# A change to a kernel

A Trainium2 kernel in raw Bass. Each change is traced through the code before it is run; then its result is given, and at the end why.

## The inputs

From the reference program:

~~~python
kernel_name = 'mk_early_fusion_d2_tok_img768_r4_771a0e'
~~~

The reference program's inputs, by name, type and shape:

~~~text
x: float32 [16, 3, 128, 128]
txt: float32 [16, 77, 192]
L0_tok_W_proj: float32 [768, 192]
L0_tok_ln1_g: float32 [768]
L0_tok_ln1_b: float32 [768]
L0_tok_ln2_g: float32 [192]
L0_tok_ln2_b: float32 [192]
L0_attn_W_qkv: float32 [192, 576]
L0_attn_b_qkv: float32 [576]
L0_attn_W_proj: float32 [192, 192]
L0_attn_b_proj: float32 [192]
L0_attn_W_gp: float32 [192, 49]
L0_attn_alpha: float32 [1]
L0_ffn_gumbel_weights: float32 [3]
L0_ffn_n1l_g: float32 [192]
L0_ffn_n1l_b: float32 [192]
L0_ffn_n1s_g: float32 [192]
L0_ffn_n1s_b: float32 [192]
L0_ffn_w_qkv: float32 [192, 576]
L0_ffn_w_proj: float32 [192, 192]
L0_ffn_b_proj: float32 [192]
L0_ffn_n2l_g: float32 [192]
L0_ffn_n2l_b: float32 [192]
L0_ffn_n2s_g: float32 [192]
L0_ffn_n2s_b: float32 [192]
L0_ffn_w_fc1: float32 [192, 768]
L0_ffn_b_fc1: float32 [768]
L0_ffn_w_fc2: float32 [768, 192]
L0_ffn_b_fc2: float32 [192]
L1_attn_wq: float32 [4, 192, 192]
L1_attn_wk: float32 [4, 192, 192]
L1_attn_wv: float32 [4, 192, 192]
L1_attn_wo: float32 [4, 192, 192]
L1_attn_w_gate: float32 [192, 768]
L1_attn_w_up: float32 [192, 768]
L1_ffn_in_weight: float32 [768, 192]
L1_ffn_in_bias: float32 [768]
L1_ffn_out_weight: float32 [768, 192]
~~~

## The kernel

This version passes the check below. Parts that the changes do not touch are left out, as marked.

~~~python
from contextlib import ExitStack
import concourse.bass as bass
from concourse import mybir
F32 = mybir.dt.float32
BF16 = mybir.dt.bfloat16
ALU = mybir.AluOpType
ACT = mybir.ActivationFunctionType
AX = mybir.AxisListType
P = 128
C = 192
C1 = C - P
B, SEQ, NPATCH = 16, 141, 64
SLOT = 144
NTOK = B * SLOT
# ... lines 15 to 17 left out
PK = PD // P
PT_TILES = B * NPATCH // P
HID = 768
HM = HID // P
NH, HD, HP = 12, 16, 32
HB = NH // 4
EXPERTS = 4
WIN = 64
GP = 49
NR, HC = 6, 96
UH = 3
UNITS = NH // UH + 1
TAIL = SEQ - HP
# ... lines 31 to 36 stand in the diff
    with ExitStack() as ctx:
        def sb(name, shape, dt=F32):
# ... lines 39 to 45 stand in the diff
        ident = sb("ident", [P, P])
        identb = sb("identb", [P, P], BF16)
        stats = sb("stats", [P, TILES, 6])
        mv = sb("mv", [P, TILES, 2])
        rstd = sb("rstd", [P, TILES])
        rstd2 = sb("rstd2", [P, TILES])
        veps = sb("veps", [P, TILES])
        tmp = sb("tmp", [P, TILES])
        nhalf = sb("nhalf", [P, TILES])
        vecs = sb("vecs", [P, 64])
        rows = sb("rows", [P, 5, C])
        LN2G, LN2B, BV0, B2L, B2S = range(5)
        V_LN1G, V_LN1B, V_BQ, V_BK, V_BP0, V_N1L, V_N1S, V_N2L, V_N2S, V_BPL, V_B1, V_FB, V_GUM, V_ALPHA, V_HEAD = \
# ... lines 59 to 62 left out
        XB = sb("XB", [P, 2, SEQ])
# ... lines 64 to 66 left out
        def phase_sem(names):
            phase_n[0] += 1
            got = [nc.alloc_semaphore(name=f"{x}_{phase_n[0]}") for x in names]
            open_sems.extend(got)
            return got
# ... lines 72 to 75 left out
        w_early, w_ffn, w_fold, w_exp, w_last = (sem(f"weights_{x}") for x in ("attention", "ffn", "fold", "experts", "last"))
        early = ctx.enter_context(ExitStack())
        def esb(name, shape):
            return early.enter_context(nc.sbuf_tensor(name, shape, F32))
# ... lines 80 to 83 left out
        tokw = tok.enter_context(nc.sbuf_tensor("tokw", [P, PK, C], F32))
        PAIRS = PT_TILES // 2
        s_p = phase_sem([f"patches_loaded{q}" for q in range(PAIRS)])
        s_w, = phase_sem(["tok_weights"])
        s_vec, s_const, s_zero, s_vstep = (sem(x) for x in ("vectors_loaded", "constants_ready", "zeroed", "vector_step"))
        with nc.Block() as block:
            @block.sync
            def _(sp):
                sp.dma_start(vecs[:, :], d["vecs"]).then_inc(s_vec, 16)
                sp.dma_start(tokw[:, :, :], d["tok_w"].rearrange("(k p) n -> p k n", p=P)).then_inc(s_w, 16)
                for q in range(PAIRS):
                    sp.dma_start(xp[:, 2 * q:2 * q + 2, :],
                                 d["patches"].rearrange("(t p) n -> p t n", p=P)[:, 2 * q:2 * q + 2, :]
                                 ).then_inc(s_p[q], 16)
            @block.scalar
            def _(act):
                act.dma_start(rows[:, :, :], d["rows"]).then_inc(s_vec, 16)
                act.wait_ge(s_vec, 32)
                nc.scalar.activation(alo[:, 0:1], vecs[:, V_ALPHA:V_ALPHA + 1], ACT.Exp, scale=-1.0)
            @block.gpsimd
            def _(pool):
                nc.gpsimd.memset(ident[:, :], 0.0).then_inc(s_zero, 1)
                pool.wait_ge(s_zero, 1)
                nc.gpsimd.affine_select(out=ident[:, :], in_=ident[:, :], compare_op=ALU.not_equal, fill=1.0,
                                        base=0, pattern=[[-1, P]], channel_multiplier=1).then_inc(s_const, 1)
            @block.vector
            def _(dve):
# ... lines 111 to 116 left out
                nc.vector.tensor_tensor(gs[:, 1:2], vecs[:, V_GUM:V_GUM + 1], vecs[:, V_GUM + 1:V_GUM + 2],
                                        ALU.add).then_inc(s_vstep, 1)
                dve.wait_ge(s_vstep, 2)
                nc.vector.tensor_tensor(gs[:, 2:3], gs[:, 1:2], vecs[:, V_GUM + 2:V_GUM + 3],
                                        ALU.add).then_inc(s_vstep, 1)
# ... lines 122 to 127 left out
        with nc.Block() as block:
            s_a, = phase_sem(["sigmoid_step"])
            @block.vector
            def _(dve):
                nc.vector.tensor_scalar(alo[:, 1:2], alo[:, 0:1], 1.0, None, ALU.add).then_inc(s_a, 1)
                dve.wait_ge(s_a, 1)
                nc.vector.reciprocal(alo[:, 2:3], alo[:, 1:2]).then_inc(s_a, 1)
                dve.wait_ge(s_a, 2)
                nc.vector.tensor_scalar(alo[:, 3:4], alo[:, 2:3], -1.0, 1.0, ALU.mult, ALU.add)
        with ExitStack() as ph:
            def psb(name, shape, dt=F32):
                return ph.enter_context(nc.sbuf_tensor(name, shape, dt))
# ... lines 140 to 252 left out
                    def transpose(t):
                        pe.wait_ge(s_nrm, t + 1)
                        if t >= 2:
                            pe.wait_ge(s_ev, 2 * t - 2)
                        for j in range(PK):
                            tr = nc.tensor.transpose(bank[2 * (t % 2) + j // 4][:, (j % 4) * P:(j % 4 + 1) * P],
                                                     xpn[t % 4][:, j * P:(j + 1) * P], ident[:, :])
                        tr.then_inc(s_tr, 1)
# ... lines 261 to 294 left out
        NG, RING = 6, 4
        def residual_norm(src, finish, save, twice, affine, beside=None):
# ... lines 297 to 304 left out
                    def _(sp):
                        if "sync" in beside:
                            beside["sync"](sp)
# ... lines 308 to 410 left out
        with ExitStack() as ph:
            def psb(name, shape, dt=F32):
                return ph.enter_context(nc.sbuf_tensor(name, shape, dt))
# ... lines 414 to 419 left out
            GW = psb("a0_GW", [P, 2, P])
            GT = psb("a0_GT", [GP, SEQ])
# ... lines 422 to 436 left out
                def _(sp):
                    load_samples(sp, s_xb, s_qkv, 0, B)
# ... lines 439 to 450 left out
                    def project_v(n):
                        for i, (t0, nt) in enumerate(QA_SEGS):
                            for c in range(2):
                                mm = nc.tensor.matmul(bank[2][0:nt, i * C:(i + 1) * C], XB[:, c, t0:t0 + nt],
                                                      wqkv[:, c, 2 * C:3 * C], start=(i == 0 and c == 0),
                                                      stop=(c == 1), skip_group_check=True)
                        mm.then_inc(s_qkv, 1)
# ... lines 458 to 566 left out
                    def evacuate_v(n):
                        dve.wait_ge(s_qkv, n + 1)
                        for i, (t0, nt) in enumerate(QA_SEGS):
                            nc.vector.tensor_tensor(V[0:nt, i, :], bank[2][0:nt, i * C:(i + 1) * C],
                                                    rows[0:nt, BV0, :], ALU.add).then_inc(s_v, 1)
# ... lines 572 to 634 left out
        def heads_attention(ph, cfg):
            def psb(name, shape, dt=F32):
                return ph.enter_context(nc.sbuf_tensor(f"{cfg['name']}_{name}", shape, dt))
# ... lines 638 to 643 left out
            Q = psb("Q", [HC, 2, SEQ])
            KH = psb("KH", [HC, NR, 2, SEQ])
            V = psb("V", [P, 2, NH, HP])
            W = psb("W", [P, ns, width])
            MX, SM, RS = (psb(x, [P, ns, UH]) for x in ("MX", "SM", "RS"))
            PT = psb("PT", [P, cfg["pt_rows"], NH, SEQ])
# ... lines 650 to 682 left out
            with nc.Block() as block:
# ... lines 684 to 761 left out
                        for x, (col, m0, rows_m) in enumerate(cfg["out_tiles"]):
# ... lines 763 to 798 left out
                def _(act):
# ... lines 800 to 805 left out
                    def evacuate_v(g):
                        act.wait_ge(s_vp, g + 2)
                        for i, (t0, n_t) in enumerate(kv):
                            nc.scalar.copy(V[0:n_t, i, :, 0:HD],
                                           bank[6][0:n_t, i * C:(i + 1) * C].rearrange("p (h d) -> p h d", h=NH)
                                           ).then_inc(s_v, 1)
                    def evacuate_weights(g, u):
                        for i, w0, nk, row in t_of[u]:
                            act.wait_ge(s_tr, g * nt + (i + 1))
                            if u < UNITS - 1:
                                dst = PT[0:nk, row, UH * u:UH * (u + 1), 0:P]
                                src = bank[i % 2][0:nk, 0:UH * P].rearrange("p (r q) -> p r q", r=UH)
                            else:
                                dst = PT[0:nk, row, :, P:SEQ]
                                src = bank[i % 2][0:nk, 0:NH * HP].rearrange("p (r q) -> p r q", r=NH)[:, :, P - TAIL:HP]
                            nc.scalar.copy(dst, src).then_inc(s_pt, 1)
                    def evacuate_attended(g):
                        act.wait_ge(s_pv, g + 1)
                        nc.scalar.copy(O[:, :, :], bank[7][:, 0:HB * SEQ]).then_inc(s_os, 1)
# ... lines 825 to 845 left out
                def _(dve):
# ... lines 847 to 849 left out
                    def evacuate_k(g):
                        dve.wait_ge(s_qkp, g + 1)
                        for dst, src, mask in key_planes(0):
                            nc.vector.tensor_scalar(dst, src, mask, None, ALU.mult).then_inc(s_qk, 1)
                    def sample(g, prev, k, following):
                        def shift(u):
                            dve.wait_ge(s_mx, g * ns + (u + 1))
                            nc.vector.tensor_tensor(unit(W[:, u, :], u), unit(bank[s_ring[u % 4]], u), per_query(MX, u),
                                                    ALU.subtract).then_inc(s_sub, 1)
                        def reciprocal(u):
                            dve.wait_ge(s_sm, g * ns + (u + 1))
                            nc.vector.reciprocal(RS[:, u, :], SM[:, u, :]).then_inc(s_rc, 1)
                        for u in range(ns):
                            dve.wait_ge(s_sc, g * ns + (u + 1))
                            nc.vector.tensor_reduce(MX[:, u, :], unit(bank[s_ring[u % 4]], u), AX.X, ALU.max
                                                    ).then_inc(s_mx, 1)
                            shift(u)
                        for u in range(ns):
                            dve.wait_ge(s_ex, g * ns + (u + 1))
# ... lines 869 to 881 left out
                def _(pool):
                    def sample(g, prev, k, following):
                        for u in range(ns):
                            pool.wait_ge(s_rc, g * ns + (u + 1))
                            x = unit(W[:, u, :], u)
                            nc.gpsimd.tensor_tensor(x, x, per_query(RS, u), ALU.mult).then_inc(s_nrm, 1)
# ... lines 888 to 890 left out
        with ExitStack() as ph:
            def psb(name, shape, dt=F32):
                return ph.enter_context(nc.sbuf_tensor(name, shape, dt))
            fqk, fv, fp = f_wqk, f_wv, f_wp
            fps = psb("f_wps", [P, HB, C])
            s_fs, = phase_sem(["elastic_weights"])
            FPS_PARTS = ((0, 0, P, ((0, 64, 2), (64, 96, 1), (96, C, 0))), (1, 0, 64, ((0, 96, 1), (96, C, 0))),
                         (1, 64, P, ((0, C, 0),)), (2, 0, P, ((0, C, 0),)))
            def scale_f(pool):
                n = 0
                for b, lo, hi, parts in FPS_PARTS:
                    for c0, c1, k in parts:
                        n += 1
                        nc.gpsimd.tensor_scalar(fps[lo:hi, b, c0:c1], fp[lo:hi, b, c0:c1], gs[lo:hi, k:k + 1], None,
                                                ALU.mult).then_inc(s_fs, 1)
                        pool.wait_ge(s_fs, n)
            def ready_f(pe, run):
                if run == 0:
# ... lines 909 to 911 left out
            def finish_f(g, run, psum, s_fin):
                for c, rows_c in CH:
                    bias = vecs[0:rows_c, V_BPL + c:V_BPL + c + 1] if run == 0 else bps[0:rows_c, c:c + 1]
                    nc.vector.tensor_scalar(AT[0:rows_c, c, ds(g * SLOT, SEQ)],
                                            psum[0:rows_c, c * SEQ:(c + 1) * SEQ], bias, None, ALU.add
                                            ).then_inc(s_fin, 1)
            heads_attention(ph, {
                "name": "f", "runs": 2, "count": B // 2, "w": [(fqk, fv, fp), (fqk, fv, fps)],
                "gpsimd": scale_f, "ready": ready_f, "first": lambda run: run * (B // 2),
                "finish": finish_f, "finish_ops": 2, "out_tiles": ((0, 0, P), (SEQ, P, C1)),
                "kv": list(QA_SEGS), "pt_rows": 2, "keys": [(0, SEQ)] * UNITS,
                "parts": [[(k0, nk, row) for row, (k0, nk) in enumerate(QA_SEGS)]] * UNITS,
                "ksegs": [(k0, nk, 0, SEQ, s) for s, (k0, nk) in enumerate(QA_SEGS)],
            })
        end_phase()
        early.close()
        def add_to_xn(i, psum, dve, s):
            nc.vector.tensor_tensor(XN[:, i, :], psum, XN[:, i, :], ALU.add).then_inc(s, 1)
# ... lines 930 to 939 stand in the diff
        m_w2a, m_w2b, m_w2c = (lsb(mlp, f"m_w2{x}", [P, HM, n]) for x, n in (("a", C), ("b", 96), ("c", 64)))
        s_wm = sem("elastic_mlp_weights")
# ... lines 942 to 952 stand in the diff
                nc.gpsimd.tensor_scalar(w[:, :, :], m_w2[:, :, 0:n], vecs[:, V_GUM + k:V_GUM + k + 1], None, ALU.mult
                                        ).then_inc(s_wm, 1)
        residual_norm(XN, add_to_xn, False, False, (V_N2L, V_N2S), {"sync": load_late, "gpsimd_after": scale_mlp})
        GT_ = 3 * P
        def feed_forward(tag, w1, w2s, hid, ready, b1, groups, k_rows, finish, store=None):
            nv = len(k_rows)
            units = nv * HM
            g0, g1 = groups
            (s_up, s_gl, s_dn, s_fn, s_x, s_store) = phase_sem([
                f"{tag}_hidden", f"{tag}_gelu", f"{tag}_down", f"{tag}_finished", f"{tag}_partial", f"{tag}_stored"])
            with nc.Block() as block:
                @block.tensor
                def _(pe):
                    for s_w, n_w in ready:
                        pe.wait_ge(s_w, n_w)
                    with pe.Fori(0, g1 - g0) as g:
                        for m in range(HM):
                            for v, rows_k in enumerate(k_rows):
# ... lines 971 to 974 left out
                                for x, (c, n) in enumerate(chunks):
                                    mm = nc.tensor.matmul(bank[u % 6][:, 0:GT_], w1[0:n, c, m * P:(m + 1) * P],
                                                          XT[0:n, c, ds((g + g0) * GT_, GT_)], start=(x == 0),
                                                          stop=(x == len(chunks) - 1))
                                mm.then_inc(s_up, 1)
                        pe.wait_ge(s_gl, (g + 1) * units + 6)
                        for j in range(3):
                            pe.wait_ge(s_fn, g * 3 + (1 if j < 2 else 2))
                            for m in range(HM):
                                for v, w in enumerate(w2s):
                                    n = w.shape[2]
                                    mm = nc.tensor.matmul(bank[6 + j % 2][:, 0:n], hid[:, m * nv + v, j * P:(j + 1) * P],
                                                          w[:, m, :], start=(m == 0 and v == 0),
                                                          stop=(m == HM - 1), skip_group_check=True)
                            mm.then_inc(s_dn, 1)
                @block.scalar
                def _(act):
                    act.sem_inc(s_gl, 6)
                    with act.Fori(0, g1 - g0) as g:
                        for m in range(HM):
                            for v in range(nv):
                                u = m * nv + v
                                act.wait_ge(s_up, g * units + u + 1)
                                nc.scalar.activation(hid[:, u, :], bank[u % 6][:, 0:GT_], ACT.Gelu,
                                                     bias=vecs[:, b1 + m:b1 + m + 1]).then_inc(s_gl, 1)
                @block.vector
                def _(dve):
                    dve.sem_inc(s_fn, 1)
                    with dve.Fori(0, g1 - g0) as g:
                        for j in range(3):
                            dve.wait_ge(s_dn, g * 3 + j + 1)
                            finish(dve, (g + g0) * 3 + j, g * 3 + j, bank[6 + j % 2][:, 0:C], s_x, s_fn)
                if store:
                    @block.sync
                    def _(sp):
                        with sp.Fori(0, g1 - g0) as g:
                            sp.wait_ge(s_fn, g * 3 + 4)
                            sp.dma_start(out.rearrange("(t p) n -> p t n", p=P)[:, ds((g + g0) * 3, 3), :],
                                         H[:, ds((g + g0) * 3, 3), :]).then_inc(s_store, 16)
                        sp.wait_ge(s_store, 16 * (g1 - g0))
        with ExitStack() as ph:
            def psb(name, shape, dt=F32):
                return ph.enter_context(nc.sbuf_tensor(name, shape, dt))
            hid = psb("m_hid", [P, 3 * HM, GT_])
            part = psb("m_part", [P, C])
            def finish_m(row):
                def finish(dve, tile, count, psum, s_x, s_fn):
                    h = H[:, ds(tile, 1), :].rearrange("p t n -> p (t n)")
                    x = XN[:, ds(tile, 1), :].rearrange("p t n -> p (t n)")
                    nc.vector.tensor_tensor(part[:, :], psum, x, ALU.add).then_inc(s_x, 1)
                    dve.wait_ge(s_x, count * 3 + 1)
                    nc.vector.tensor_tensor(part[:, :], part[:, :], rows[:, row, :], ALU.add).then_inc(s_x, 1)
                    dve.wait_ge(s_x, count * 3 + 2)
                    nc.vector.tensor_tensor(h, part[:, :], h, ALU.add).then_inc(s_x, 1)
                    dve.wait_ge(s_x, count * 3 + 3)
                    dve.sem_inc(s_fn, 1)
                return finish
            feed_forward("wide", m_w1, (m_w2,), hid, ((w_ffn, 32),), V_B1, (0, 3), (C,), finish_m(B2L))
            feed_forward("elastic", m_w1, (m_w2a, m_w2b, m_w2c), hid, ((s_wm, 3),), V_B1, (3, 6), (C, 96, 64),
                         finish_m(B2S))
        end_phase()
# ... lines 1036 to 1102 stand in the diff
            with nc.Block() as block:
                @block.scalar
                def _(act):
                    for g in range(PARTS):
                        cols = slice(g * part_n, (g + 1) * part_n)
                        nc.scalar.activation(AT[:, 0, cols], GU[:, 0, cols], ACT.Silu).then_inc(s_sl, 1)
                        nc.scalar.activation(AT[C1:P, 1, cols], GU[0:C1, 1, cols], ACT.Silu).then_inc(s_sl, 1)
                @block.vector
                def _(dve):
                    for g in range(PARTS):
                        cols = slice(g * part_n, (g + 1) * part_n)
                        dve.wait_ge(s_sl, g * 2 + 1)
                        nc.vector.tensor_tensor(AT[:, 0, cols], AT[:, 0, cols], GU[:, 2, cols], ALU.mult)
                        dve.wait_ge(s_sl, g * 2 + 2)
                        nc.vector.tensor_tensor(AT[0:C1, 1, cols], AT[C1:P, 1, cols], GU[C1:P, 1, cols], ALU.mult)
        end_phase()
        residual_norm(H, add_to_h, False, False, None)
        with ExitStack() as ph:
            def psb(name, shape, dt=F32):
                return ph.enter_context(nc.sbuf_tensor(name, shape, dt))
            hid = psb("l_hid", [P, HM, GT_])
            def finish_l(dve, tile, count, psum, s_x, s_fn):
                h = H[:, ds(tile, 1), :].rearrange("p t n -> p (t n)")
                nc.vector.tensor_tensor(h, psum, h, ALU.add).then_inc(s_fn, 1)
            feed_forward("last", g_w1, (g_w2,), hid, ((w_last, 32),), V_FB, (0, 6), (C,), finish_l, store=True)
# ... lines 1128 to 1141 left out
def lay_out(**inputs):
# ... lines 1143 to 1167 left out
    for r in range(NR):
        head[r * HD:(r + 1) * HD, r] = 1.0
        at = (96 + (r - 4) * HD) if r >= 4 else 64 + r * HD
# ... lines 1171 to 1198 left out
~~~

## The check

Each version is built for the chip and then run in the instruction-level simulator with its race detector on. The run must end, and the outputs must be finite and agree with the reference within bounds. A version can fail by a data race, a semaphore race, a deadlock, NaN or inf, wrong values, a read of memory that it has not written, or a refusal by the build. The simulator fills memory that was never written with NaN and refuses most reads of bytes that still belong to an earlier tile. The race detector takes semaphore waits and drains, with what follows from them, as order. Queue order serves between TensorE's matmuls and transposes, except in the row-tile case below; on another engine it does not order a compute instruction's write after an earlier compute instruction's read, whatever the distance. It also counts as data races, when nothing orders them, two engines on one PSUM bank and 32-partition quadrant, reads included; two matmuls from different row tiles of one tiling mode into one bank and quadrant; and two Pool instructions in which different Q7 cores both read or both write the same 16 partitions, the cores being counted from each operand's start partition. A wait on an engine's compute instruction covers its earlier compute instructions. Most reads of SBUF or PSUM bytes last written under another tensor's name are refused, padding included.

## Change 1, to the kernel above

~~~diff
--- before.py
+++ after.py
@@ -31,6 +31,9 @@
 CH = ((0, P), (1, C1))
 QA_SEGS = ((0, 71), (71, 70))
 NEG = -1e30
+QK_PIECES = ((0, 0, 96), (96, 256, 32), (128, 128, 96), (224, 320, 32),
+             (256, 288, 32), (288, 224, 32), (320, 352, 32), (352, 96, 32))
+SLOT_HEADS = tuple((2 * i, 2 * i + 1, (8, 10, 9, 11)[i])[x] for i in range(4) for x in range(3))
 def ds(a, n):
     return bass.ds(a, n)
 def fusion_kernel(nc: bass.Bass, d: dict, out: bass.AP):
@@ -39,7 +42,9 @@
             return ctx.enter_context(nc.sbuf_tensor(name, shape, dt))
         def sem(name):
             return ctx.enter_context(nc.semaphore(name))
-        bank = [ctx.enter_context(nc.psum_tensor(f"bank{i}", [P, 512], F32)) for i in range(8)]
+        banks = ctx.enter_context(nc.psum_tensor("banks", [P, 8, 512], F32))
+        bank = [banks[:, i, :] for i in range(8)]
+        pair23 = banks[:, 2:4, :]
         H = sb("H", [P, TILES, C])
         XN = sb("XN", [P, TILES, C])
         XT = sb("XT", [P, 2, NTOK])
@@ -930,10 +935,18 @@
         late = ctx.enter_context(ExitStack())
         def lsb(stack, name, shape):
             return stack.enter_context(nc.sbuf_tensor(name, shape, F32))
-        gu_w = lsb(late, "e_guw", [P, EXPERTS, HB, 2 * C])
+        gu_w0 = lsb(late, "e_guw0", [P, EXPERTS, 2 * C])
+        gu_w1 = lsb(late, "e_guw1", [P, EXPERTS // 2, 2 * C])
         ew = [(lsb(late, f"e_wqk{e}", [P, 2, 2 * C]), lsb(late, f"e_wv{e}", [P, 2, C])) for e in range(EXPERTS)]
+        KT, NKT = P - (WIN - 1), SEQ - P + WIN - 1
+        NT = SEQ - P
+        mask4 = late.enter_context(nc.sbuf_tensor("e_mask4", [P, 4, P], BF16))
+        maskt = late.enter_context(nc.sbuf_tensor("e_maskt", [NT, NKT], BF16))
+        headm = lsb(late, "e_headm", [P, 8])
+        parity = lsb(late, "e_parity", [P, 2])
+        s_mk = sem("expert_masks")
         fold = ctx.enter_context(ExitStack())
-        eo = lsb(fold, "e_o", [P, EXPERTS, 2 * HB * P])
+        eo = lsb(fold, "e_o", [P, EXPERTS, 2, C])
         eg = lsb(fold, "e_g", [P, EXPERTS, 2 * 2 * C])
         mlp = ctx.enter_context(ExitStack())
         m_w1, m_w2 = lsb(mlp, "m_w1", [P, 2, HID]), lsb(mlp, "m_w2", [P, HM, C])
@@ -942,11 +955,14 @@
         def load_late(sp):
             sp.dma_start(m_w1[:, :, :], d["f_w1"]).then_inc(w_ffn, 16)
             sp.dma_start(m_w2[:, :, :], d["f_w2"]).then_inc(w_ffn, 16)
-            sp.dma_start(eo[:, :, :], d["e_o"].rearrange("e p c n -> p e (c n)")).then_inc(w_fold, 16)
+            for e in range(EXPERTS):
+                sp.dma_start(eo[:, e, :, :].rearrange("p c (h x) -> p (c h) x", x=HD),
+                             d["e_o"][e].rearrange("p c (h x) -> p (c h) x", x=HP)[:, :, 0:HD]).then_inc(w_fold, 16)
             sp.dma_start(eg[:, :, :], d["e_gu"].rearrange("e p c n -> p e (c n)")).then_inc(w_fold, 16)
             for e in range(EXPERTS):
-                for dst, src in zip(ew[e], ("e_qk", "e_v")):
-                    sp.dma_start(dst[:, :, :], d[src][e]).then_inc(w_exp, 16)
+                for to, at, n in QK_PIECES:
+                    sp.dma_start(ew[e][0][:, :, to:to + n], d["e_qk"][e][:, :, at:at + n]).then_inc(w_exp, 16)
+                sp.dma_start(ew[e][1][:, :, :], d["e_v"][e]).then_inc(w_exp, 16)
         def scale_mlp(pool):
             pool.wait_ge(w_ffn, 32)
             for k, (w, n) in enumerate(((m_w2a, C), (m_w2b, 96), (m_w2c, 64))):
@@ -1036,67 +1052,362 @@
         mlp.close()
         s_f, s_c = phase_sem(["folded", "fold_evacuated"])
         def fold_products(pe):
-            pe.wait_ge(w_fold, 32)
+            pe.wait_ge(w_fold, 16 * (EXPERTS + 1))
             for e in range(EXPERTS):
-                for b in range(HB):
-                    u = e * HB + b
+                for b, rows_b in CH:
+                    u = e * 2 + b
                     if u >= 2:
                         pe.wait_ge(s_c, u - 1)
                     for c, n in CH:
-                        mm = nc.tensor.matmul(bank[6 + u % 2][:, 0:2 * C],
-                                              eo[0:n, e, c * HB * P + b * P:c * HB * P + (b + 1) * P],
+                        mm = nc.tensor.matmul(bank[6 + u % 2][0:rows_b, 0:2 * C],
+                                              eo[0:n, e, c, b * P:b * P + rows_b],
                                               eg[0:n, e, c * 2 * C:(c + 1) * 2 * C],
                                               start=(c == 0), stop=(c == 1))
                     mm.then_inc(s_f, 1)
         def fold_evacuate(act):
-            for u in range(EXPERTS * HB):
-                act.wait_ge(s_f, u + 1)
-                nc.scalar.copy(gu_w[:, u // HB, u % HB, :], bank[6 + u % 2][:, 0:2 * C]).then_inc(s_c, 1)
-        residual_norm(H, None, False, False, None, {"tensor": fold_products, "scalar": fold_evacuate})
+            for e in range(EXPERTS):
+                act.wait_ge(s_f, 2 * e + 1)
+                nc.scalar.copy(gu_w0[:, e, :], bank[6][:, 0:2 * C]).then_inc(s_c, 1)
+                act.wait_ge(s_f, 2 * e + 2)
+                lo = e % 2 * C1
+                nc.scalar.copy(gu_w1[lo:lo + C1, e // 2, :], bank[7][0:C1, 0:2 * C]).then_inc(s_c, 1)
+        def build_masks(pool):
+            n = 0
+            def select(buf, cond, fill, base, pattern, cm):
+                return nc.gpsimd.affine_select(out=buf, in_=buf, compare_op=cond, fill=fill, base=base,
+                                               pattern=pattern, channel_multiplier=cm)
+            nc.gpsimd.memset(mask4[:, :, :], 0.0).then_inc(s_mk, 1)
+            nc.gpsimd.memset(maskt[:, :], 0.0).then_inc(s_mk, 1)
+            nc.gpsimd.memset(headm[:, :], float(HD) ** -0.5).then_inc(s_mk, 1)
+            pool.wait_ge(s_mk, 3)
+            for i in range(4):
+                m = mask4[HP * i:HP * (i + 1), :, :]
+                select(m, ALU.is_ge, NEG, 0, [[HP, 4], [-1, P]], 1).then_inc(s_mk, 1)
+                pool.wait_ge(s_mk, 2 * i + 4)
+                select(m, ALU.is_ge, NEG, WIN - 1, [[-HP, 4], [1, P]], -1).then_inc(s_mk, 1)
+                pool.wait_ge(s_mk, 2 * i + 5)
+            select(maskt[:, :], ALU.is_ge, NEG, P - KT, [[-1, NKT]], 1).then_inc(s_mk, 1)
+            pool.wait_ge(s_mk, 12)
+            select(maskt[:, :], ALU.is_ge, NEG, WIN - 1 - (P - KT), [[1, NKT]], -1).then_inc(s_mk, 1)
+            select(headm[:, :], ALU.is_ge, 0.0, 0, [[-HD, 8]], 1).then_inc(s_mk, 1)
+            pool.wait_ge(s_mk, 14)
+            select(headm[:, :], ALU.is_ge, 0.0, HD - 1, [[HD, 8]], -1).then_inc(s_mk, 1)
+            pool.wait_ge(s_mk, 15)
+            nc.gpsimd.tensor_tensor(parity[:, :], headm[:, 0:2], headm[:, 2:4], ALU.add).then_inc(s_mk, 1)
+            for k in (4, 6):
+                pool.wait_ge(s_mk, 16 + (k - 4) // 2)
+                nc.gpsimd.tensor_tensor(parity[:, :], parity[:, :], headm[:, k:k + 2], ALU.add).then_inc(s_mk, 1)
+        MASKS_BUILT = 18
+        residual_norm(H, None, False, False, None, {"tensor": fold_products, "scalar": fold_evacuate,
+                                                     "gpsimd_after": build_masks})
         fold.close()
         g_w1, g_w2 = lsb(late, "l_w1", [P, 2, HID]), lsb(late, "l_w2", [P, HM, C])
         with ExitStack() as ph:
             def psb(name, shape, dt=F32):
                 return ph.enter_context(nc.sbuf_tensor(name, shape, dt))
             GU = psb("e_GU", [P, HB, NTOK])
-            KT, NKT = P - (WIN - 1), SEQ - P + WIN - 1
-            mka, mkb = psb("e_mka", [P, P], BF16), psb("e_mkb", [P, NKT], BF16)
-            s_m, = phase_sem(["masks"])
+            Qe = psb("e_Q", [P, 3, P])
+            Km = psb("e_K", [P, 2, SEQ])
+            BQ = psb("e_BQ", [P, 2, 8, NT])
+            MX = psb("e_MX", [P, 12])
+            MXT = psb("e_MXT", [P, 2])
+            W = [psb(f"e_W{i}", [P, 12, P]) for i in range(2)]
+            WT = [psb(f"e_WT{i}", [P, 2, NKT]) for i in range(2)]
+            SM, RS = ([psb(f"e_{x}{i}", [P, 12]) for i in range(2)] for x in ("SM", "RS"))
+            SMT, RST = ([psb(f"e_{x}{i}", [P, 2]) for i in range(2)] for x in ("SMT", "RST"))
+            PT = psb("e_PT", [P, 12, P])
+            PTT = psb("e_PTT", [NKT, 12, NT])
+            VP = [psb(f"e_V{i}", [P, 2, 12, HP]) for i in range(2)]
+            ON = psb("e_ON", [P, 2, SEQ])
+            REP = psb("e_REP", [NT, 8, NT], BF16)
+            N = B * EXPERTS
+            NTR = 8 * NT
+            S0 = 3 * P
+            SEGS = ((0, P), (KT, NKT))
+            O0 = 12 * NT
+            slot_of = {h: t for t, h in enumerate(SLOT_HEADS)}
+            (s_set, s_qkp, s_k, s_q, s_sc, s_st, s_mx, s_ex, s_rc, s_nm, s_tr, s_pa, s_pd, s_vp, s_v, s_pv, s_o,
+             s_gu, s_gc) = phase_sem([
+                "buffers_set", "qk_projected", "k_evacuated", "q_evacuated", "scores", "tail_scores", "maxima",
+                "exponentials", "reciprocals", "normalised", "weights_transposed", "weights_evacuated_act",
+                "weights_evacuated_dve", "v_projected", "v_evacuated", "attended", "attended_evacuated",
+                "out_projected", "out_copied"])
+            def tokens(n):
+                return n // EXPERTS * SLOT
+            def tail_rows(buf):
+                return buf[0:NTR]
             with nc.Block() as block:
+                @block.sync
+                def _(sp):
+                    sp.dma_start(g_w1[:, :, :], d["g_w1"]).then_inc(w_last, 16)
+                    sp.dma_start(g_w2[:, :, :], d["g_w2"]).then_inc(w_last, 16)
+                @block.tensor
+                def _(pe):
+                    def project_qk(n):
+                        if n:
+                            pe.wait_ge(s_v, 2 * n - 2)
+                        w, t0 = ew[n % EXPERTS][0], tokens(n)
+                        for m in range(3):
+                            for c in range(2):
+                                mm = nc.tensor.matmul(bank[6][:, m * SEQ:(m + 1) * SEQ], w[:, c, m * P:(m + 1) * P],
+                                                      XT[:, c, t0:t0 + SEQ], start=(m == 0 and c == 0), stop=(c == 1),
+                                                      skip_group_check=True)
+                        mm.then_inc(s_qkp, 1)
+                    def project_v(n):
+                        last = min(n + 2, N)
+                        pe.wait_ge(s_k, 3 * last)
+                        pe.wait_ge(s_q, 5 * last)
+                        w, t0 = ew[n % EXPERTS][1], tokens(n)
+                        for i, (k0, nk) in enumerate(SEGS):
+                            for c in range(2):
+                                mm = nc.tensor.matmul(bank[6][0:nk, i * C:(i + 1) * C], XT[:, c, t0 + k0:t0 + k0 + nk],
+                                                      w[:, c, :], start=(i == 0 and c == 0), stop=(c == 1),
+                                                      skip_group_check=True)
+                        mm.then_inc(s_vp, 1)
+                    def scores(n):
+                        pe.wait_ge(s_k, 3 * n + 3)
+                        pe.wait_ge(s_q, 5 * n + 5)
+                        if n:
+                            pe.wait_ge(s_ex, 5 * n)
+                        for j in range(4):
+                            for i in range(4):
+                                nc.tensor.matmul(bank[i][HP * j:HP * (j + 1), 0:S0],
+                                                 identb[HP * i:HP * (i + 1), HP * i:HP * (i + 1)],
+                                                 mask4[HP * i:HP * (i + 1), j, :].unsqueeze(1).broadcast_to([HP, 3, P]),
+                                                 start=True, stop=False, tile_position=(HP * i, HP * j),
+                                                 skip_group_check=True)
+                        for i in range(2):
+                            nc.tensor.matmul(bank[2 + i][0:NTR, S0:S0 + NKT],
+                                             REP[:, :, :], maskt[:, :],
+                                             start=False, stop=False, skip_group_check=True)
+                        for x in range(3):
+                            q, k = (0, 1, 2)[x], (0, 0, 1)[x]
+                            for i in range(4):
+                                mm = nc.tensor.matmul(bank[i][:, x * P:(x + 1) * P], Qe[HP * i:HP * (i + 1), q, :],
+                                                      Km[HP * i:HP * (i + 1), k, 0:P], start=False, stop=True,
+                                                      tile_position=(HP * i, 0), skip_group_check=True)
+                        mm.then_inc(s_sc, 1)
+                        for i in range(2):
+                            mm = nc.tensor.matmul(bank[2 + i][0:NTR, S0:S0 + NKT], BQ[:, i, :, :], Km[:, i, KT:SEQ],
+                                                  start=False, stop=True, skip_group_check=True)
+                        mm.then_inc(s_st, 1)
+                    def transpose(n, u):
+                        dst = bank[4 + u % 2]
+                        for t in range(4 * u, 4 * u + 4):
+                            tr = nc.tensor.transpose(dst[:, (t % 4) * P:(t % 4 + 1) * P], W[n % 2][:, t, :], ident[:, :])
+                        tr.then_inc(s_tr, 1)
+                    def transpose_tail(n):
+                        nc.tensor.transpose(bank[5][0:NKT, 0:NTR], WT[n % 2][0:NTR, 0, :], ident[0:NTR, 0:NTR])
+                        nc.tensor.transpose(bank[5][0:NKT, NTR:12 * NT], WT[n % 2][0:4 * NT, 1, :],
+                                            ident[0:4 * NT, 0:4 * NT]).then_inc(s_tr, 1)
+                    def attend(n):
+                        pe.wait_ge(s_pd, 2 * n + 2)
+                        pe.wait_ge(s_v, 2 * n + 2)
+                        strip1 = 2 * (n % 2)
+                        seen = set()
+                        for heads in ((0, 2, 4, 6), (1, 3, 5, 7), (8, 10), (9, 11)):
+                            for h in heads:
+                                c, col = (h // 2, O0) if h < 8 else (strip1 + (h - 8) // 2, O0 + SEQ)
+                                nc.tensor.matmul(bank[5][HP * c:HP * (c + 1), col:col + P], VP[n % 2][:, 0, h, :],
+                                                 PT[:, slot_of[h], :], start=(c not in seen), stop=(h % 2 == 1),
+                                                 tile_position=(0, HP * c), skip_group_check=True)
+                                seen.add(c)
+                        for heads in ((0, 2, 4, 6), (1, 3, 5, 7), (8, 10), (9, 11)):
+                            for h in heads:
+                                c, col = (h // 2, O0) if h < 8 else (strip1 + (h - 8) // 2, O0 + SEQ)
+                                mm = nc.tensor.matmul(bank[5][HP * c:HP * (c + 1), col + P:col + SEQ],
+                                                      VP[n % 2][0:NKT, 1, h, :], PTT[:, h, :], start=False,
+                                                      stop=(h % 2 == 1), tile_position=(0, HP * c),
+                                                      skip_group_check=True)
+                        mm.then_inc(s_pv, 1)
+                    def out_project(n):
+                        e = n % EXPERTS
+                        pe.wait_ge(s_o, 2 * n + 2)
+                        if e == 0 and n:
+                            pe.wait_ge(s_gc, n // EXPERTS)
+                        for m in range(3):
+                            mm = nc.tensor.matmul(bank[7][:, m * SEQ:(m + 1) * SEQ], gu_w0[:, e, m * P:(m + 1) * P],
+                                                  ON[:, 0, :], start=(e == 0 and m == 0), stop=False,
+                                                  skip_group_check=True)
+                        if e % 2:
+                            for m in range(3):
+                                mm = nc.tensor.matmul(bank[7][:, m * SEQ:(m + 1) * SEQ],
+                                                      gu_w1[:, e // 2, m * P:(m + 1) * P], ON[:, 1, :], start=False,
+                                                      stop=(e == EXPERTS - 1), skip_group_check=True)
+                        mm.then_inc(s_gu, 1)
+                    pe.wait_ge(w_exp, (len(QK_PIECES) + 1) * 16 * EXPERTS)
+                    pe.wait_ge(s_mk, MASKS_BUILT)
+                    pe.wait_ge(s_set, 3)
+                    project_qk(0)
+                    for n in range(N + 2):
+                        if 1 <= n <= N:
+                            if n >= 2:
+                                pe.wait_ge(s_pd, 2 * n - 3)
+                            pe.wait_ge(s_nm, 5 * n - 3)
+                            transpose(n - 1, 0)
+                            if n >= 2:
+                                pe.wait_ge(s_o, 2 * n - 2)
+                            pe.wait_ge(s_nm, 5 * n - 2)
+                            transpose(n - 1, 1)
+                        if n < N:
+                            scores(n)
+                        if n + 1 < N:
+                            project_qk(n + 1)
+                        if 1 <= n <= N:
+                            pe.wait_ge(s_pa, 2 * n - 1)
+                            pe.wait_ge(s_nm, 5 * n - 1)
+                            transpose(n - 1, 2)
+                            pe.wait_ge(s_pa, 2 * n)
+                            pe.wait_ge(s_nm, 5 * n)
+                            transpose_tail(n - 1)
+                        if n >= 2:
+                            out_project(n - 2)
+                        if n < N:
+                            project_v(n)
+                        if 1 <= n <= N:
+                            attend(n - 1)
+                @block.scalar
+                def _(act):
+                    def evacuate_k(n):
+                        act.wait_ge(s_qkp, n + 1)
+                        act.wait_ge(s_q, 5 * n + 5)
+                        nc.scalar.copy(Km[:, 0, :], bank[6][:, SEQ:2 * SEQ]).then_inc(s_k, 1)
+                        for lo in (0, C1):
+                            nc.scalar.copy(Km[lo:lo + C1, 1, :], bank[6][C1:P, 2 * SEQ:3 * SEQ]).then_inc(s_k, 1)
+                    def evacuate_weights(n, u):
+                        act.wait_ge(s_tr, 4 * n + u + 1)
+                        nc.scalar.copy(PT[:, 4 * u:4 * u + 4, :], bank[4 + u][:, 0:4 * P]).then_inc(s_pa, 1)
+                    def exponentials(n, i):
+                        act.wait_ge(s_mx, 4 * n + (1, 2, 4, 4)[i])
+                        for x in range(3):
+                            t = 3 * i + x
+                            ex = nc.scalar.activation(W[n % 2][:, t, :], bank[i][:, x * P:(x + 1) * P], ACT.Exp,
+                                                      bias=MX[:, t:t + 1], accum_out=SM[n % 2][:, t:t + 1])
+                        ex.then_inc(s_ex, 1)
+                    def exponentials_tail(n):
+                        for i in range(2):
+                            ex = nc.scalar.activation(tail_rows(WT[n % 2])[:, i, :], tail_rows(bank[2 + i])[:, S0:S0 + NKT],
+                                                      ACT.Exp, bias=tail_rows(MXT)[:, i:i + 1],
+                                                      accum_out=tail_rows(SMT[n % 2])[:, i:i + 1])
+                        ex.then_inc(s_ex, 1)
+                    evacuate_k(0)
+                    for n in range(N + 1):
+                        if n:
+                            evacuate_weights(n - 1, 0)
+                            evacuate_weights(n - 1, 1)
+                        if n < N:
+                            exponentials(n, 0)
+                            exponentials(n, 1)
+                            if n + 1 < N:
+                                evacuate_k(n + 1)
+                            exponentials(n, 2)
+                            exponentials(n, 3)
+                            exponentials_tail(n)
                 @block.vector
                 def _(dve):
-                    nc.vector.memset(GU[:, :, :], 0.0)
+                    def evacuate_q(n):
+                        dve.wait_ge(s_qkp, n + 1)
+                        if n == 0:
+                            dve.wait_ge(s_mk, MASKS_BUILT)
+                        nc.vector.tensor_tensor(Qe[:, 0:2, :], bank[6][:, 0:P].unsqueeze(1).broadcast_to([P, 2, P]),
+                                                parity[:, :].unsqueeze(2).broadcast_to([P, 2, P]), ALU.mult
+                                                ).then_inc(s_q, 1)
+                        for k, lo in enumerate((0, C1)):
+                            nc.vector.tensor_scalar(Qe[lo:lo + C1, 2, :], bank[6][0:C1, 2 * SEQ:2 * SEQ + P],
+                                                    parity[0:C1, k:k + 1], None, ALU.mult).then_inc(s_q, 1)
+                        for i, (rows_i, nh) in enumerate(((P, 8), (C1, 4))):
+                            q0 = 2 * i * SEQ + P
+                            nc.vector.tensor_tensor(BQ[0:rows_i, i, 0:nh, :],
+                                                    bank[6][0:rows_i, q0:q0 + NT].unsqueeze(1).broadcast_to([rows_i, nh, NT]),
+                                                    headm[0:rows_i, 0:nh].unsqueeze(2).broadcast_to([rows_i, nh, NT]),
+                                                    ALU.mult).then_inc(s_q, 1)
+                    def maxima(n):
+                        dve.wait_ge(s_sc, n + 1)
+                        for i in range(2):
+                            nc.vector.tensor_reduce(MX[:, 3 * i:3 * i + 3],
+                                                    bank[i][:, 0:S0].rearrange("p (x k) -> p x k", x=3), AX.X, ALU.max,
+                                                    negate=True).then_inc(s_mx, 1)
+                        nc.vector.tensor_reduce(MX[:, 6:12].rearrange("p (i x) -> p i x", i=2),
+                                                pair23[:, :, 0:S0].rearrange("p i (x k) -> p i x k", x=3), AX.X, ALU.max,
+                                                negate=True).then_inc(s_mx, 1)
+                        dve.wait_ge(s_st, n + 1)
+                        nc.vector.tensor_reduce(MXT[0:NTR, :], pair23[0:NTR, :, S0:S0 + NKT], AX.X, ALU.max, negate=True
+                                                ).then_inc(s_mx, 1)
+                    def reciprocals(n, lo, hi, done):
+                        dve.wait_ge(s_ex, 5 * n + done)
+                        nc.vector.reciprocal(RS[n % 2][:, lo:hi], SM[n % 2][:, lo:hi]).then_inc(s_rc, 1)
+                    def evacuate_weights(n):
+                        dve.wait_ge(s_tr, 4 * n + 3)
+                        nc.vector.tensor_copy(PT[:, 8:12, :], bank[4][:, 0:4 * P]).then_inc(s_pd, 1)
+                        dve.wait_ge(s_tr, 4 * n + 4)
+                        nc.vector.tensor_copy(PTT[:, :, :], bank[5][0:NKT, 0:12 * NT]).then_inc(s_pd, 1)
+                    def evacuate_v(n):
+                        dve.wait_ge(s_vp, n + 1)
+                        for i, (k0, nk) in enumerate(SEGS):
+                            nc.vector.tensor_copy(
+                                VP[n % 2][0:nk, i, :, :].rearrange("p (g a) x -> p g (a x)", a=2)
+                                .rearrange("p g (b d) -> p g b d", d=HD)[:, :, 0:4:3, :],
+                                bank[6][0:nk, i * C:(i + 1) * C].rearrange("p (g b d) -> p g b d", b=2, d=HD)
+                            ).then_inc(s_v, 1)
+                    def evacuate_attended(n):
+                        dve.wait_ge(s_pv, n + 1)
+                        if n:
+                            dve.wait_ge(s_gu, n)
+                        nc.vector.tensor_copy(ON[:, 0, :], bank[5][:, O0:O0 + SEQ]).then_inc(s_o, 1)
+                        lo = n % 2 * C1
+                        nc.vector.tensor_copy(ON[lo:lo + C1, 1, :], bank[5][lo:lo + C1, O0 + SEQ:O0 + 2 * SEQ]
+                                              ).then_inc(s_o, 1)
+                    def copy_out(s):
+                        dve.wait_ge(s_gu, EXPERTS * (s + 1))
+                        nc.vector.tensor_copy(GU[:, :, s * SLOT:s * SLOT + SEQ],
+                                              bank[7][:, 0:HB * SEQ].rearrange("p (b q) -> p b q", b=HB)
+                                              ).then_inc(s_gc, 1)
+                    nc.vector.memset(BQ[:, 1, :, :], 0.0).then_inc(s_set, 1)
+                    nc.vector.tensor_copy(REP[:, :, :], identb[0:NT, 0:NT].unsqueeze(1).broadcast_to([NT, 8, NT])
+                                          ).then_inc(s_set, 1)
+                    for i in range(2):
+                        nc.vector.memset(VP[i][:, :, :, :], 0.0)
+                    nc.vector.memset(GU[:, :, :].rearrange("p b (s t) -> p b s t", t=SLOT)[:, :, :, SEQ:SLOT], 0.0
+                                     ).then_inc(s_set, 1)
+                    dve.wait_ge(s_set, 3)
+                    evacuate_q(0)
+                    for n in range(N + 2):
+                        if n >= 2:
+                            evacuate_attended(n - 2)
+                        if n < N:
+                            maxima(n)
+                        if n + 1 < N:
+                            evacuate_q(n + 1)
+                        if n < N:
+                            reciprocals(n, 0, 6, 2)
+                        if 1 <= n <= N:
+                            evacuate_weights(n - 1)
+                        if n >= 5 and n % EXPERTS == 1:
+                            copy_out((n - 5) // EXPERTS)
+                        if n < N:
+                            reciprocals(n, 6, 9, 3)
+                            evacuate_v(n)
+                            reciprocals(n, 9, 12, 4)
+                            dve.wait_ge(s_ex, 5 * n + 5)
+                            nc.vector.reciprocal(RST[n % 2][0:NTR, :], SMT[n % 2][0:NTR, :]).then_inc(s_rc, 1)
                 @block.gpsimd
                 def _(pool):
-                    n = 0
-                    for mk, nf, spans in ((mka, P, [(0, P, 0)]),
-                                          (mkb, NKT, [(HP * r, HP * (r + 1), TAIL - KT) for r in range(4)])):
-                        n += 1
-                        nc.gpsimd.memset(mk[:, :], 0.0).then_inc(s_m, 1)
-                        for lo, hi, base in spans:
-                            for b_, c_ in ((base, 1), (WIN - 1 - base, -1)):
-                                pool.wait_ge(s_m, n)
-                                n += 1
-                                nc.gpsimd.affine_select(out=mk[lo:hi, :], in_=mk[lo:hi, :], compare_op=ALU.is_ge,
-                                                        fill=NEG, base=b_, pattern=[[-c_, nf]], channel_multiplier=c_
-                                                        ).then_inc(s_m, 1)
-                        pool.wait_ge(s_m, n)
-            def load_last(sp):
-                sp.dma_start(g_w1[:, :, :], d["g_w1"]).then_inc(w_last, 16)
-                sp.dma_start(g_w2[:, :, :], d["g_w2"]).then_inc(w_last, 16)
-            def finish_e(g, run, psum, s_fin):
-                gu = GU[:, :, ds((g - run * B) * SLOT, SEQ)]
-                nc.vector.tensor_tensor(gu, psum[:, 0:HB * SEQ].rearrange("p (b q) -> p b q", b=HB), gu, ALU.add
-                                        ).then_inc(s_fin, 1)
-            heads_attention(ph, {
-                "name": "e", "runs": EXPERTS, "count": B, "w": [(*ew[e], gu_w[:, e, :, :]) for e in range(EXPERTS)],
-                "sync": load_last, "ready": lambda pe, run: pe.wait_ge(w_exp, 2 * 16 * EXPERTS),
-                "first": lambda run: 0,
-                "finish": finish_e, "finish_ops": 1, "out_tiles": tuple((b * SEQ, b * P, P) for b in range(HB)),
-                "kv": [(0, P), (KT, NKT)], "pt_rows": 1, "masks": [mka] * (UNITS - 1) + [mkb],
-                "keys": [(0, P)] * (UNITS - 1) + [(KT, NKT)], "parts": [[(0, P, 0)]] * (UNITS - 1) + [[(0, NKT, 0)]],
-                "ksegs": [(0, P, 0, P, 0), (KT, NKT, P, SEQ - P, 0)],
-            })
+                    def normalise(n, i):
+                        x = W[n % 2][:, 3 * i:3 * i + 3, :]
+                        nc.gpsimd.tensor_tensor(x, x, RS[n % 2][:, 3 * i:3 * i + 3].unsqueeze(2).broadcast_to([P, 3, P]),
+                                                ALU.mult).then_inc(s_nm, 1)
+                    for n in range(N):
+                        pool.wait_ge(s_rc, 4 * n + 1)
+                        normalise(n, 0)
+                        normalise(n, 1)
+                        pool.wait_ge(s_rc, 4 * n + 2)
+                        normalise(n, 2)
+                        pool.wait_ge(s_rc, 4 * n + 3)
+                        normalise(n, 3)
+                        pool.wait_ge(s_rc, 4 * n + 4)
+                        x = WT[n % 2][0:NTR, :, :]
+                        nc.gpsimd.tensor_tensor(x, x, RST[n % 2][0:NTR, :].unsqueeze(2).broadcast_to([NTR, 2, NKT]),
+                                                ALU.mult).then_inc(s_nm, 1)
             PARTS = 3
             part_n = NTOK // PARTS
             s_sl, = phase_sem(["silu"])
~~~

### Trace

1. Hunks in order.
- Constants: adds `QK_PIECES` (eight column moves) and `SLOT_HEADS` (12 slots).
- PSUM: eight tensors become one `banks` [P, 8, 512], with views `bank[i]` and `pair23` (banks 2 and 3).
- Late weights: `gu_w0`, `gu_w1`, `mask4`, `maskt`, `headm`, `parity`, semaphore `s_mk`; `eo` becomes [P, 4, 2, C].
- Loads: `eo` in 4 DMAs plus `eg` on `w_fold`; 9 DMAs per expert on `w_exp`.
- Fold and masks: `fold_products` in units of 128 and 64 rows on banks 6/7, `build_masks` on Pool. The expert phase is rewritten with 64 unrolled sample-expert steps: banks 0-3 scores, 4/5 transposes, 5 attended, 6 projections, 7 output sum. The old `heads_attention` call goes, with its waits.

2. Do the load counts match? `w_fold`: 4 + 1 DMAs, 80, and the wait is `16 * (EXPERTS + 1)` = 80. `w_exp`: 9*16*4 = 576, and the wait is (8+1)*16*4 = 576. The `eo` shapes: destination [P, 24, 16]; source 768/32 = 24 (chunk, head) groups, sliced to 16. Equal.

3. Do the QK pieces keep heads together? The source ranges 0-96, 96-128, 128-224, 224-256, 256-288, 288-320, 320-352, 352-384 are each used once. The printed `at = (96 + (r - 4) * HD) if r >= 4 else 64 + r * HD` places the second half's keys at rows 64.. and 96.., which fits K6-9 at 320..384 and K10-11 at 96..128. The destination is then Q0-7, K0-7, Q8-11 with K8-11. Consistent with the slices of `bank[6]` that the new code reads.

4. Fold: unit u uses bank 6+u%2 and waits `s_c >= u-1`, meaning unit u-2 is evacuated. Evacuation reads bank 6 at `s_f >= 2e+1` and bank 7 at 2e+2. For e=1, `gu_w1[64:128, 0]` is written. Ordered.

5. `s_mk` by hand: memsets 1-3; i=0 gives 4, 5; i=3 gives 10, 11; `maskt` 12, wait 12, 13; `headm` 14, wait 14, 15, wait 15; `parity` 16, wait 16, 17, wait 17, 18. `MASKS_BUILT = 18`. The tail mask bases: query 128+p, key 65+j, q-k = 63+p-j, so base 63; the second base is 63-63 = 0. Right values. DVE waits for 18 before using `parity` and `headm`.

6. Does a slot hold its named head? Rows 32i of planes 0 and 1 hold heads 2i and 2i+1. Plane 2 has rows 0-63 with even parity (heads 8, 10) and rows 64-127 with odd parity (9, 11). That equals `(8, 10, 9, 11)[i]`.

7. Bank 6. `project_qk(n+1)` waits `s_v >= 2n`, so `evacuate_v(n-1)` is finished. `project_v(n)` waits `s_k` 3(n+2) and `s_q` 5(n+2), capped at N. ACT's `evacuate_k` waits `s_q >= 5n+5`, so DVE has left the bank. For n=0, `project_qk(1)` follows `scores(0)`, which waited 3 and 5. No overlap.

8. Banks 4 and 5, iteration n: u=0 waits `s_pd >= 2n-3` (the copy of slots 8-11 of n-2). u=1 waits `s_o >= 2n-2`. u=2 waits `s_pa >= 2n-1`, the tail `s_pa >= 2n`. `attend` waits `s_pd >= 2n+2`; its lack of a direct `s_pa` wait is covered by the one before `transpose_tail` in that iteration. Columns 156..438 fit 512. The first head of each strip has start=True and clears that quadrant; heads 8-11 and the tails then overwrite at first write. Sound.

9. Bank 7 and `ON`: out_project(4) waits `s_gc >= 1`; copy_out(0) at n=5 waits `s_gu >= 4`, met by out_project(3) in PE iteration 5. The last is n=65, s=15, `s_gu >= 64`. `evacuate_attended(n)` waits `s_gu >= n`. These counts have no cycle.

10. Double buffers: exponentials(n) write `W[n%2]` after `s_mx >= 4n+1`, which follows `s_sc >= n+1`, which follows all PE work of iteration n-1, including the transposes of n-2. `MX` is single, and maxima(n) follows scores(n), which waited `s_ex >= 5n`. Closed by `pe.wait_ge(s_ex, 5 * n)`.

11. Banks 0-3, ACT against DVE. Exponentials on bank 0 wait 4n+1, on bank 1 4n+2, on banks 2 and 3 4n+4, after all of DVE's reductions. So ACT never meets DVE there.

12. Banks 2 and 3, PE against DVE. PE in `scores(n)`: the last x=2, i=3 matmul does `mm.then_inc(s_sc, 1)`. Only afterwards does it issue `nc.tensor.matmul(bank[2 + i][0:NTR, S0:S0 + NKT], BQ[:, i, :, :], ...)` for i=0,1, then `mm.then_inc(s_st, 1)`. These write banks 2 and 3, columns 384..460, partitions 0..103, all four quadrants.
DVE in `maxima(n)`: `dve.wait_ge(s_sc, n + 1)`, reductions of banks 0 and 1, then the reduction of `pair23[:, :, 0:S0]`, which reads banks 2 and 3 on 128 partitions. `dve.wait_ge(s_st, n + 1)` comes only after it.
Is there another order? For n=0, DVE holds `s_set`, `s_mk` 18, `s_qkp` 1 and `s_sc` 1; `s_sc` = 1 covers PE only up to the x=2 matmuls. The tail matmuls need nothing from the maxima of n. The two bank reductions in front of the read take time but give no edge. So the BQ write and the DVE read of bank 2, quadrants 0-3, are unordered. Disjoint columns do not help: the Trainium skill's PSUM page says TensorE-write with VectorE-read on one bank and quadrant collides whichever bytes are touched, and the guard must be by bank.

13. Row tiles: the REP matmul has K=13 at row 0 into banks 2 and 3, with no printed tile position, while the score matmuls into those banks sit at rows 64 and 96. If it runs as a 32-row tile of the same mode, that is a second unordered pair. The printed lines do not show its tile size, so this stays open and is not needed.

14. The SBUF total cannot be formed from the printed lines; rows 64..127 of `XT` chunk 1 are written in omitted lines.

15. Weighing: step 12 occurs at n=0 and in every one of the 64 steps, on every schedule, since no wait lies between. The other waits close, and values would be right if the bank were guarded. Forecast: the race detector reports PE's tail-score matmul against DVE's `pair23` reduction on bank 2 or 3.

Verdict before the run: it fails with a data race (chance of passing: 5 in 100).

### Result

The version failed with a data race.

~~~text
PsumBankConflict: PSUM bank conflict (core 0): PE WRITE(banks) and the earlier PE WRITE(banks) both use PSUM bank 2, partitions 0-31, and nothing orders them: the earlier instruction is PE instruction #2641 and engine PE is only synchronized with PE instructions through #2624. PSUM collision: two Tensor Engine matmuls from different row tiles (stationary operands at SBUF partitions 0 and 64, tiling mode 32x128) write the same PSUM bank quadrant (partitions 0-103 and 0-127) without ordering. The PE array runs different row tiles of one tiling mode concurrently; on trn2 this is NRT error 1004 (PSUM_COLLISION) at 4 or more fp32 columns per matmul and silently wrong sums at 1-2 columns.
Prior Instruction I-4690 :  PE Matmult out=[dt.float32@banks_set+1408:[[4096, 104], [1, 76]]] in=[dt.bfloat16@e_maskt_set:[[76, 13], [1, 76]], dt.bfloat16@e_REP_set:[[104, 13], [1, 104]]] start_tensor_calc=False stop_tensor_calc=False tile_size=(32, 128) tile_position=(0, 0) 
Current Instruction I-4694 :  PE Matmult out=[dt.float32@banks_set+1024:[[4096, 128], [1, 128]]] in=[dt.float32@e_K_set+18048:[[282, 32], [1, 128]], dt.float32@e_Q_set+24576:[[384, 32], [1, 128]]] start_tensor_calc=False stop_tensor_calc=True tile_size=(32, 128) tile_position=(64, 0) 
~~~

## Trying a fix

Step 13 left this pair open: I-4690 runs `REP` with K=13 as tile (32, 128) at row 0, I-4694 the head scores at row 64, both in bank 2. A repair needs one row tile, here all 128 rows; step 12's `s_st` wait must also precede the `pair23` read.

~~~diff
--- before.py
+++ after.py
@@ -942,5 +942,5 @@
         NT = SEQ - P
         mask4 = late.enter_context(nc.sbuf_tensor("e_mask4", [P, 4, P], BF16))
-        maskt = late.enter_context(nc.sbuf_tensor("e_maskt", [NT, NKT], BF16))
+        maskt = late.enter_context(nc.sbuf_tensor("e_maskt", [P, NKT], BF16))
         headm = lsb(late, "e_headm", [P, 8])
         parity = lsb(late, "e_parity", [P, 2])
@@ -1120,5 +1120,5 @@
             VP = [psb(f"e_V{i}", [P, 2, 12, HP]) for i in range(2)]
             ON = psb("e_ON", [P, 2, SEQ])
-            REP = psb("e_REP", [NT, 8, NT], BF16)
+            REP = psb("e_REP", [P, 8, NT], BF16)
             N = B * EXPERTS
             NTR = 8 * NT
@@ -1328,8 +1328,8 @@
                                                     bank[i][:, 0:S0].rearrange("p (x k) -> p x k", x=3), AX.X, ALU.max,
                                                     negate=True).then_inc(s_mx, 1)
+                        dve.wait_ge(s_st, n + 1)
                         nc.vector.tensor_reduce(MX[:, 6:12].rearrange("p (i x) -> p i x", i=2),
                                                 pair23[:, :, 0:S0].rearrange("p i (x k) -> p i x k", x=3), AX.X, ALU.max,
                                                 negate=True).then_inc(s_mx, 1)
-                        dve.wait_ge(s_st, n + 1)
                         nc.vector.tensor_reduce(MXT[0:NTR, :], pair23[0:NTR, :, S0:S0 + NKT], AX.X, ALU.max, negate=True
                                                 ).then_inc(s_mx, 1)
@@ -1364,5 +1364,5 @@
                                               ).then_inc(s_gc, 1)
                     nc.vector.memset(BQ[:, 1, :, :], 0.0).then_inc(s_set, 1)
-                    nc.vector.tensor_copy(REP[:, :, :], identb[0:NT, 0:NT].unsqueeze(1).broadcast_to([NT, 8, NT])
+                    nc.vector.tensor_copy(REP[:, :, :], identb[:, 0:NT].unsqueeze(1).broadcast_to([P, 8, NT])
                                           ).then_inc(s_set, 1)
                     for i in range(2):
~~~

With K=128 the `REP` matmul spans every row group, a different tiling mode from the 32-row scores, so queue order serves. Rows 13 to 127 of `REP` are zero and those of `maskt` finite, so the sums stay. The `s_st` wait depends on nothing later from DVE, so it adds no cycle. Bytes per partition and counts are unchanged. Left-out lines likely fill all of `identb`; a further hidden fault in the long rewrite is the main risk. Chance of passing: 82 in 100.

The patched version passed the check.

The run confirms that the patched version passes; it was not run on a chip. The patch cures the reported overlap. The `s_st` hunk, not tested alone, orders the `BQ` matmuls before the `pair23` reduction; their overlap was the race of step 12. "A repair needs one row tile" is false: the scores keep 32-row tiles, and a different tiling mode suffices. That `identb` is filled outside its first 13 rows was a guess at left-out lines, marked likely.

## Why change 1 failed

The deciding rule is in the check's text: two matmuls from different row tiles of one tiling mode may not write one PSUM bank and quadrant unordered. The PSUM page says the same. What kept the old expert phase clear of this stands in left-out lines.

A chip can be harmed if the two overlap in time: the writes are 76 and 128 columns wide, and the PSUM page gives error 1004 at 4 or more.

The trace in hindsight. The outcome was reached by another pair than the one forecast. Step 12's race of the BQ matmul against DVE's `pair23` read stands against the code, though no run reported it, and the patched version no longer has it. Step 13 named the reported pair but left it open ("its tile size"); the message settles it.

Step 15 is false in its forecast: "reports PE's tail-score matmul against DVE's `pair23` reduction" should be PE against PE. A DVE wait alone would leave the REP collision in place.

Step 3 leans on left-out packing lines.

To carry over. When a small-K matmul is added to banks filled by row-tiled matmuls, take its row tile from its operands' start partition and K, and compare it with every unordered matmul of that tiling mode in the same bank and quadrant. Where a reduction is widened over several banks, let its wait cover every matmul into a bank and quadrant that it reads, whatever the columns, unless that matmul is itself held until the reduction has finished.
